# A change to a kernel

A Trainium2 kernel in raw Bass. Each change is traced through the code before it is run; then its result is given, and at the end why.

## The inputs

From the reference program:

~~~python
kernel_name = 'mk_gnn_resnorm_d2_gnn_r32_e8f6f0'
~~~

The reference program's inputs, by name, type and shape:

~~~text
x: float32 [512, 256]
src: int32 [16384]
dst: int32 [16384]
edge_attr_512: float32 [16384, 512]
L0_gnn_m0_w: float32 [512, 256]
L0_gnn_m0_b: float32 [256]
L0_gnn_m1_w: float32 [256, 256]
L0_gnn_m1_b: float32 [256]
L0_gnn_m2_w: float32 [256, 256]
L0_gnn_m2_b: float32 [256]
L0_gnn_d0_w: float32 [256, 1024]
L0_gnn_d0_b: float32 [1024]
L0_gnn_d1_w: float32 [1024, 1024]
L0_gnn_d1_b: float32 [1024]
L0_gnn_d2_w: float32 [1024, 256]
L0_gnn_d2_b: float32 [256]
L0_gnn_ln1_g: float32 [256]
L0_gnn_ln1_b: float32 [256]
L0_gnn_ln2_g: float32 [256]
L0_gnn_ln2_b: float32 [256]
L1_gnn_Wq: float32 [256, 256]
L1_gnn_Wk: float32 [256, 256]
L1_gnn_Wv: float32 [256, 256]
L1_gnn_O_w: float32 [256, 256]
L1_gnn_O_b: float32 [256]
L1_gnn_ln1_w: float32 [256]
L1_gnn_ln1_b: float32 [256]
L1_gnn_f1_w: float32 [256, 512]
L1_gnn_f1_b: float32 [512]
L1_gnn_f2_w: float32 [512, 256]
L1_gnn_f2_b: float32 [256]
L1_gnn_ln2_w: float32 [256]
L1_gnn_ln2_b: float32 [256]
L1_gnn_gru_w_ih: float32 [256, 768]
L1_gnn_gru_w_hh: float32 [256, 768]
L1_gnn_gru_b_ih: float32 [768]
L1_gnn_gru_b_hh: float32 [768]
~~~

## The kernel

This version passes the check below. Parts that the changes do not touch are left out, as marked.

~~~python
from contextlib import ExitStack
import concourse.bass as bass
from concourse import mybir
F32 = mybir.dt.float32
F32R = mybir.dt.float32r
BF16 = mybir.dt.bfloat16
FP16 = mybir.dt.float16
I32 = mybir.dt.int32
ALU = mybir.AluOpType
ACT = mybir.ActivationFunctionType
AX_X = mybir.AxisListType.X
P = 128
N = 512
H = 256
E = 16384
EIN = 512
D = 1024
HEADS = 8
DH = H // HEADS
BLK = 512
TB = BLK // P
NBLK = E // BLK
KE = EIN // P
KH = H // P
KD = D // P
NC = N // P
# ... lines 27 to 33 stand in the diff
                  ("t_ln1_w", KH), ("t_ln1_b", KH), ("f1_b", 4), ("t_ln2_w", KH), ("t_ln2_b", KH)):
    COLS[_name] = (_at, _n)
    _at += _n
NCOLS = _at
ROWS = {}
_at = 0
for _name, _n in (("ln1_g", H), ("ln1_b", H), ("d2_b", H), ("ln2_g", H), ("ln2_b", H), ("O_b", H),
                  ("t_ln1_w", H), ("t_ln1_b", H), ("f2_b", H), ("t_ln2_w", H), ("t_ln2_b", H),
                  ("b_ih", 3 * H), ("b_hh", 3 * H)):
    ROWS[_name] = (_at, _n)
    _at += _n
NROWS = _at
def gnn_kernel(nc, x_rows_d, edges_d, src_d, dst_d, w0_d, w1_d, w2_d, m2b_d, cols_d, rows_d, d0_d, d1_d, d2_d,
               wqk_d, wv_d, wo_d, f1_d, f2_d, wih_d, whh_d, out_d):
    ctx = ExitStack()
    with ctx:
        mem = [ctx]
        def sb(name, shape, dt=F32):
            return mem[0].enter_context(nc.sbuf_tensor(name, shape, dt))
        def sem(name):
            return ctx.enter_context(nc.semaphore(name))
        x_rows = sb("x_rows", [P, NC, H])
        cols = sb("cols", [P, NCOLS])
        d0_w = sb("d0_w", [P, KH, D])
        d1_w = sb("d1_w", [P, KD, D])
        count = sb("count", [P, NC, N])
        ident = sb("ident", [P, P])
        edge_mem = ExitStack()
        mem[0] = edge_mem
# ... lines 63 to 79 left out
        src_hot = sb("src_hot", [P, 2, TB, N], F32R)
        dst_hot = sb("dst_hot", [P, 2, TB, N], BF16)
        pack_hot = sb("pack_hot", [P, 2, TB, 2 * P], BF16)
        iota_i = sb("iota_i", [P, N], I32)
        iota = sb("iota", [P, N], FP16)
        src_i = sb("src_i", [P, E // P], I32)
        dst_i = sb("dst_i", [P, E // P], I32)
        src_f = sb("src_f", [P, E // P])
        dst_f = sb("dst_f", [P, E // P])
        src_far = sb("src_far", [P, E // P])
        src_in = sb("src_in", [P, E // P])
        src_unit = sb("src_unit", [P, E // P])
        packed = w_raw[:, 0:2 * N].bitcast(I32).rearrange("p (r n) -> p r n", r=2)
        part = w_raw[:, 2 * N:4 * N].bitcast(I32).rearrange("p (r n) -> p r n", r=2)
# ... lines 94 to 114 stand in the diff
        h_rows = sb("h_rows", [P, NC, H])
        skip = sb("skip", [P, NC, H])
# ... lines 117 to 142 stand in the diff
            at, _ = COLS[name]
            return cols[:, at + i:at + i + 1]
        def row(name, lo=0, n=None):
            at, size = ROWS[name]
            return rows[:, at + lo:at + lo + (n or size)]
        def row_all(name):
# ... lines 149 to 155 stand in the diff
        idx_step = sem("idx_step")
        x_hi_done, x_lo_done = sem("x_hi_done"), sem("x_lo_done")
        l0_done, l1_done, l2_done = sem("l0_done"), sem("l1_done"), sem("l2_done")
        gelu0, gelu1, gelu2 = sem("gelu0"), sem("gelu1"), sem("gelu2")
        lo0_done, lo1_done, lo2_done = sem("lo0_done"), sem("lo1_done"), sem("lo2_done")
        m2_biased = sem("m2_biased")
        hot_ready, tile_summed = sem("hot_ready"), sem("tile_summed")
        count_out, count_step = sem("count_out"), sem("count_step")
# ... lines 164 to 176 stand in the diff
        def wait(eng, s, value):
            if not isinstance(value, int) or value > 0:
                eng.wait_ge(s, value)
        LEAD = 2
        ROUNDS = (NBLK - LEAD - 2) // WINDOW
        class Iteration:
# ... lines 183 to 185 left out
            def count(self, per_block, more=0):
# ... lines 187 to 195 left out
        def iterations(eng, one):
            for b in range(LEAD):
                one(Iteration(b))
            with eng.Fori(0, ROUNDS) as rnd:
                for j in range(WINDOW):
                    one(Iteration(LEAD + j, rnd))
            for b in range(LEAD + ROUNDS * WINDOW, NBLK + 1):
                one(Iteration(b))
# ... lines 204 to 208 left out
        def _(sp):
            def load_x(b, par, split):
                wait(sp, x_lo_done, split)
                src = edges_d[b] if isinstance(b, int) else edges_d[bass.ds(b, 1)].rearrange("a p n -> p (a n)")
                sp.dma_start(x_raw[:, par].rearrange("p k e -> p (k e)"), src).then_inc(x_loaded[par], 16)
            sp.dma_start(w_raw[:, 0:KE * H], w0_d).then_inc(w_loaded, 16)
            load_x(0, 0, 0)
            sp.dma_start(w_raw[:, KE * H:(KE + KH) * H], w1_d).then_inc(w_loaded, 16)
            sp.dma_start(w_raw[:, (KE + KH) * H:], w2_d).then_inc(w_loaded, 16)
            load_x(1, 1, 0)
            with sp.Fori(0, (NBLK - 2) // 2) as g:
                for par in range(2):
# ... lines 221 to 235 stand in the diff
            pool.memset(ident[:], 0.0).then_inc(ident_zero, 1)
            pool.wait_ge(ident_zero, 1)
            pool.affine_select(out=ident[:], in_=ident[:], compare_op=ALU.not_equal, fill=1.0, base=0,
                               pattern=[[-1, P]], channel_multiplier=1).then_inc(ident_ready, 1)
        @block.scalar
        def _(act):
            act.dma_start(src_i[:], src_d).then_inc(idx_loaded, 16)
            act.dma_start(dst_i[:], dst_d).then_inc(idx_loaded, 16)
            act.dma_start(cols[:], cols_d).then_inc(cols_loaded, 16)
            act.dma_start(m2b[:].rearrange("p a f -> p (a f)"), m2b_d.to_broadcast([P, 2 * H])).then_inc(m2b_loaded, 16)
            act.dma_start(x_rows[:].rearrange("p c f -> p (c f)"), x_rows_d).then_inc(early_loaded, 16)
            act.dma_start(d0_w[:].rearrange("p a b -> p (a b)"), d0_d).then_inc(early_loaded, 16)
            act.dma_start(d1_w[:].rearrange("p a b -> p (a b)"), d1_d).then_inc(early_loaded, 16)
            act.wait_ge(cols_loaded, 16)
            def edge(it):
                if it.has(1):
                    for h in range(2):
                        act.wait_ge(m2_biased, it.count(2, h - 1))
                        wait(act, lo2_done, it.count(2, h - 3))
                        nc.scalar.activation(m2[:, h], m2_in[:, h], ACT.Gelu)
                        wait(act, tile_summed, it.count(4, 2 * h - 6))
                        nc.scalar.activation(m2_hi[:, h], m2_in[:, h], ACT.Gelu).then_inc(gelu2, 1)
                if it.has():
                    for done, lo_done, read, out, out_hi, bank, bias, signal in (
                            (l0_done, lo0_done, l1_done, m0, m0_hi, bank0(it), "m0_b", gelu0),
                            (l1_done, lo1_done, l2_done, m1, m1_hi, bank1(it), "m1_b", gelu1)):
                        for m in range(KH):
                            act.wait_ge(done, it.count(2, m + 1))
                            wait(act, lo_done, it.count(2, m - 1))
                            nc.scalar.activation(out[:, m], ps[:, bank + m], ACT.Gelu, bias=col(bias, m))
                            wait(act, read, it.count(2, 0))
                            nc.scalar.activation(out_hi[:, m], ps[:, bank + m], ACT.Gelu,
                                                 bias=col(bias, m)).then_inc(signal, 1)
                if it.phase == 0 and it.has(1):
                    act.wait_ge(tile_summed, it.count(4, 0))
                    act.wait_ge(count_step, it.windows(8, -7))
                    for r in range(2):
                        nc.scalar.activation(packed[:, r], ps[:, CNT + r], ACT.Copy).then_inc(count_out, 1)
            iterations(act, edge)
            for m in range(KH):
                nc.scalar.activation(sum_T[:, m], ps[:, SUM + m], ACT.Copy, scale=1.0 / 30.0).then_inc(sum_scaled, 1)
            turned = [0]
            def affine(scale=None, bias=None):
                turned[0] += 1
                act.wait_ge(hat_turned, turned[0])
                for k in range(KH):
                    if scale:
                        nc.scalar.activation(act_T[:, k], ps[:, 2 + k], ACT.Identity, bias=col(bias, k),
# ... lines 284 to 296 stand in the diff
                nc.scalar.activation(qk_rows[:, c], ps[:, c % 2], ACT.Copy).then_inc(qkv_out, 1)
# ... lines 298 to 303 stand in the diff
                act.wait_ge(f1_done, m + 1)
                nc.scalar.activation(f1_T[:, m], ps[:, 4 + m], ACT.Relu, bias=col("f1_b", m)).then_inc(f1_relu, 1)
            affine("t_ln2_w", "t_ln2_b")
            for c in range(NC):
                act.wait_ge(rz_ready, c + 1)
                nc.scalar.activation(rz[:, c], rz[:, c], ACT.Sigmoid).then_inc(rz_sig, 1)
                if c:
                    act.wait_ge(cand_ready, c)
                    nc.scalar.activation(cand[:, c - 1], cand[:, c - 1], ACT.Tanh).then_inc(cand_tanh, 1)
            act.wait_ge(cand_ready, NC)
            nc.scalar.activation(cand[:, NC - 1], cand[:, NC - 1], ACT.Tanh).then_inc(cand_tanh, 1)
        @block.vector
        def _(dve):
# ... lines 317 to 321 left out
            def rest_x(par, half, hi):
                dve.wait_ge(x_hi_done, hi)
                ks = slice(2 * half, 2 * half + 2)
                nc.vector.tensor_tensor(x_lo[:, par, ks], x_raw[:, par, ks], x_hi[:, par, ks].bitcast(F32),
                                        ALU.subtract).then_inc(x_lo_done, 1)
            nc.vector.memset(count[:], 0.0).then_inc(count_step, 1)
            for n, (lo, hi) in enumerate((W0, W1, W2)):
                dve.wait_ge(w_loaded, 48)
                nc.vector.tensor_copy(w_hi[:, lo:hi], w_raw[:, lo:hi]).then_inc(w_hi_done, 1)
# ... lines 331 to 333 left out
                nc.vector.tensor_tensor(w_lo[:, lo:hi], w_raw[:, lo:hi], w_hi[:, lo:hi].bitcast(F32),
                                        ALU.subtract).then_inc(w_split, 1)
# ... lines 336 to 344 left out
            nc.vector.tensor_scalar(src_far[:], src_f[:], float(N // 2), None, ALU.is_ge).then_inc(idx_step, 1)
            dve.wait_ge(idx_step, 4)
            nc.vector.scalar_tensor_tensor(src_in[:], src_far[:], -float(N // 2), src_f[:], ALU.mult,
                                           ALU.add).then_inc(idx_step, 1)
            nc.vector.tensor_scalar(src_unit[:], src_far[:], float((1 << PACK_BITS) - 1), 1.0, ALU.mult,
                                    ALU.add).then_inc(idx_step, 1)
            dve.wait_ge(idx_step, 6)
            dve.wait_ge(m2b_loaded, 16)
            def hot(it, t):
                wait(dve, tile_summed, it.count(4, t - 7))
# ... lines 355 to 360 left out
            def rest(it, m, gelu, x, hi, lo, signal, back=0):
                dve.wait_ge(gelu, it.count(2, m + 1 - 2 * back))
                nc.vector.tensor_tensor(lo[:, m], x[:, m], hi[:, m].bitcast(F32), ALU.subtract).then_inc(signal, 1)
            def unpack(it, r):
# ... lines 365 to 370 left out
                for q in range(2):
                    dve.wait_ge(count_step, it.windows(8, 4 * r + q - 6))
                    s = 2 * q + r
                    nc.vector.tensor_tensor(count[:, s], count[:, s], part[:, q], ALU.add).then_inc(count_step, 1)
            def edge(it):
# ... lines 376 to 378 left out
                if it.has(1):
                    for h in range(2):
                        dve.wait_ge(l2_done, it.count(2, h - 1))
                        wait(dve, gelu2, it.count(2, h - 3))
                        nc.vector.tensor_tensor(m2_in[:, h], ps[:, (2 - bank0(it)) + h], m2b[:].rearrange("p a f -> p (a f)"),
                                                ALU.add).then_inc(m2_biased, 1)
                if more:
# ... lines 386 to 388 left out
                    split_x(nxt, None, landed, it.count(2, 0))
                if it.has(1):
                    rest(it, 0, gelu2, m2, m2_hi, m2_lo, lo2_done, 1)
                if more:
                    rest_x(nxt, 0, it.count(1, 2))
# ... lines 394 to 397 left out
                if it.has():
                    rest(it, 0, gelu0, m0, m0_hi, m0_lo, lo0_done)
                    if more:
                        rest_x(nxt, 1, it.count(1, 2))
# ... lines 402 to 409 left out
                    unpack(it, 1)
            iterations(dve, edge)
            for r in range(2):
                unpack(Iteration(NBLK), r)
            steps = [0]
            def link(ins):
# ... lines 416 to 432 stand in the diff
                for _ in range(3):
                    link(nc.vector.tensor_tensor(sq[:, cs], rstd[:, cs], rstd[:, cs], ALU.mult))
# ... lines 435 to 447 stand in the diff
                link(nc.vector.tensor_tensor(h_rows[:], h_rows[:], row_all(bias), ALU.add))
# ... lines 449 to 488 stand in the diff
            link(nc.vector.tensor_reduce(top[:], flat, AX_X, ALU.max))
            nc.vector.tensor_tensor(flat, flat, each_g(top), ALU.subtract).then_inc(scores_ready, 1)
            dve.wait_ge(exp_done, 1)
# ... lines 492 to 535 stand in the diff
        def _(pe):
            def w(n, k, m, part):
                at = ((0, KE, KE + KH)[n] + k) * H
                return part[:, at + m * P:at + (m + 1) * P]
            def passes(a_hi, a_lo, b_hi, b_lo):
                return (a_hi, b_hi), (a_hi, b_lo), (a_lo, b_hi)
            def layer(it, n, bank, hi, lo, chunks, free, free_count, in_ready, in_count, done):
                for m in range(KH):
                    wait(pe, free, it.count(*free_count(m)))
                    for k in range(chunks):
# ... lines 546 to 548 left out
                        ops = passes(w(n, k, m, w_hi), w(n, k, m, w_lo), hi[:, k], lo[:, k])
                        for i, (a, b) in enumerate(ops):
                            last = nc.tensor.matmul(ps[:, bank + m], a, b, start=(k == 0 and i == 0),
                                                    stop=(k == chunks - 1 and i == 2))
                    last.then_inc(done, 1)
            def sum_tile(it, t):
                par = 1 - it.par
                pe.wait_ge(hot_ready, it.count(4, t - 3))
                pe.wait_ge(lo2_done, it.count(2, t // 2 - 1))
# ... lines 558 to 563 left out
                for m in range(KH):
                    for i, part in enumerate((m2_hi, m2_lo)):
                        nc.tensor.matmul(ps[:, SUM + m], part[:, half, at + m * P:at + (m + 1) * P], src_hot[:, par, t],
                                         start=(first and i == 0), stop=(final and i == 1), skip_group_check=True)
                for r in range(2):
                    last = nc.tensor.matmul(ps[:, CNT + r], pack_hot[:, par, t, r * P:(r + 1) * P], dst_hot[:, par, t],
                                            start=(phase == 0 and t == 0), stop=(phase == WINDOW - 1 and t == TB - 1),
                                            skip_group_check=True)
                last.then_inc(tile_summed, 1)
            def messages(it):
                for t in range(TB):
                    h = t // 2
                    if t % 2 == 0:
                        pe.wait_ge(gelu0, it.count(2, h + 1))
                    if t == 0:
                        pe.wait_ge(lo1_done, it.count(2, 2))
                    out = ps[:, bank0(it) + h, (t % 2) * H:(t % 2 + 1) * H]
                    for k in range(KH):
                        e = slice(t * P, (t + 1) * P)
                        at = (KE + KH + k) * H
                        ops = passes(m1_hi[:, k, e], m1_lo[:, k, e], w_hi[:, at:at + H], w_lo[:, at:at + H])
                        for i, (a, b) in enumerate(ops):
                            last = nc.tensor.matmul(out, a, b, start=(k == 0 and i == 0), stop=(k == KH - 1 and i == 2))
                    if t % 2:
                        last.then_inc(l2_done, 1)
            def edge(it):
                if it.has():
                    if it.first():
                        pe.wait_ge(w_split, 1)
                    layer(it, 0, bank0(it), x_hi[:, it.par], x_lo[:, it.par], KE, gelu1, lambda m: (2, m - 1),
                          lambda k: [(x_lo_done, it.count(2, k // 2 + 1))] if k % 2 == 0 else [], None, l0_done)
# ... lines 595 to 597 left out
                if it.has():
                    if it.first():
                        pe.wait_ge(w_split, 3)
                    layer(it, 1, bank1(it), m0_hi, m0_lo, KH, m2_biased, lambda m: (2, m - 1),
                          lambda k: [(lo0_done, it.count(2, k + 1))], None, l1_done)
# ... lines 603 to 605 left out
                if it.has():
                    messages(it)
            iterations(pe, edge)
            def turn(src, k, c, out):
                return nc.tensor.transpose(out, src, ident[:])
            pe.wait_ge(sum_scaled, 2)
            pe.wait_ge(ident_ready, 1)
# ... lines 613 to 619 stand in the diff
                for c in range(NC):
                    hats[0] += 1
                    pe.wait_ge(hat_ready, hats[0])
                    for k in range(KH):
                        last = nc.tensor.transpose(ps[:, 2 + k, c * P:(c + 1) * P], src[:, c, k * P:(k + 1) * P], ident[:])
                last.then_inc(hat_turned, 1)
                acts[0] += KH
                pe.wait_ge(act_ready, acts[0])
            def to_columns(weights, chunks, m, rhs, bank):
                for k in range(chunks):
# ... lines 630 to 656 stand in the diff
                for bank, weights, width in ((c % 2, wqk, 2 * H), (4 + c % 2, wv, H)):
                    for k in range(KH):
# ... lines 659 to 678 stand in the diff
                                     stop=(k == KH - 1))
                for at, wn in ((0, w_ih), (H, w_hh)):
                    for k in range(KH):
                        last = nc.tensor.matmul(ps[:, bank + 1, at:at + H], act_T[:, k, c * P:(c + 1) * P],
                                                wn[:, k, 2 * H:3 * H], start=(k == 0), stop=(k == KH - 1))
                last.then_inc(gru_done, 1)
def kernel(**inputs):
# ... lines 686 to 692 left out
    col_src = {"m0_b": L0 + "m0_b", "m1_b": L0 + "m1_b", "ln1_g": L0 + "ln1_g", "ln1_b": L0 + "ln1_b",
               "d0_b": L0 + "d0_b", "d1_b": L0 + "d1_b", "t_ln1_w": L1 + "ln1_w", "t_ln1_b": L1 + "ln1_b",
               "f1_b": L1 + "f1_b", "t_ln2_w": L1 + "ln2_w", "t_ln2_b": L1 + "ln2_b"}
    row_src = {"ln1_g": L0 + "ln1_g", "ln1_b": L0 + "ln1_b", "d2_b": L0 + "d2_b", "ln2_g": L0 + "ln2_g",
               "ln2_b": L0 + "ln2_b", "O_b": L1 + "O_b", "t_ln1_w": L1 + "ln1_w", "t_ln1_b": L1 + "ln1_b",
               "f2_b": L1 + "f2_b", "t_ln2_w": L1 + "ln2_w", "t_ln2_b": L1 + "ln2_b", "b_ih": L1 + "gru_b_ih",
               "b_hh": L1 + "gru_b_hh"}
    data = [
        ("x_rows", chunked(a["x"])),
        ("edges", np.ascontiguousarray(a["edge_attr_512"].reshape(NBLK, BLK, KE, P).transpose(0, 3, 2, 1)
                                       .reshape(NBLK, P, KE * BLK))),
        ("src", np.ascontiguousarray(a["src"].reshape(E // P, P).T)),
        ("dst", np.ascontiguousarray(a["dst"].reshape(E // P, P).T)),
# ... lines 706 to 708 left out
        ("rows", np.concatenate([a[row_src[n]] for n in ROWS]).reshape(1, NROWS)),
        ("d0", chunked(a[L0 + "d0_w"])), ("d1", chunked(a[L0 + "d1_w"])), ("d2", chunked(a[L0 + "d2_w"])),
# ... lines 711 to 720 left out
~~~

## The check

Each version is built for the chip and then run in the instruction-level simulator with its race detector on. The run must end, and the outputs must be finite and agree with the reference within bounds. A version can fail by a data race, a semaphore race, a deadlock, NaN or inf, wrong values, a read of memory that it has not written, or a refusal by the build. The simulator fills memory that was never written with NaN and refuses most reads of bytes that still belong to an earlier tile. The race detector takes semaphore waits and drains, with what follows from them, as order. Queue order serves between TensorE's matmuls and transposes, except in the row-tile case below; on another engine it does not order a compute instruction's write after an earlier compute instruction's read, whatever the distance. It also counts as data races, when nothing orders them, two engines on one PSUM bank and 32-partition quadrant, reads included; two matmuls from different row tiles of one tiling mode into one bank and quadrant; and two Pool instructions in which different Q7 cores both read or both write the same 16 partitions, the cores being counted from each operand's start partition. A wait on an engine's compute instruction covers its earlier compute instructions. Most reads of SBUF or PSUM bytes last written under another tensor's name are refused, padding included.

## Change 1, to the kernel above

~~~diff
--- before.py
+++ after.py
@@ -27,7 +27,7 @@
 LN_EPS = 1e-5
 WINDOW = 4
 PACK_BITS = 12
-RSQRT_SEED = 0x5F3759DF
+RSQRT_SEED = 0x5F3759DF - (1 << 22)
 COLS = {}
 _at = 0
 for _name, _n in (("m0_b", KH), ("m1_b", KH), ("ln1_g", KH), ("ln1_b", KH), ("d0_b", KD), ("d1_b", KD),
@@ -94,21 +94,11 @@
         edge_mem.close()
         node_mem = ExitStack()
         mem[0] = node_mem
-        d2_w = sb("d2_w", [P, KD, H])
-        wqk = sb("wqk", [P, KH, 2 * H])
-        wv = sb("wv", [P, KH, H])
-        wo = sb("wo", [P, KH, H])
-        f1_w = sb("f1_w", [P, KH, 2 * H])
-        f2_w = sb("f2_w", [P, 4, H])
-        w_ih = sb("w_ih", [P, KH, 3 * H])
-        w_hh = sb("w_hh", [P, KH, 3 * H])
         rows = sb("rows", [P, NROWS])
-        sum_T = sb("sum_T", [P, KH, N])
         res = sb("res", [P, NC, H])
         hat = sb("hat", [P, NC, H])
         stats = sb("stats", [P, NC, 6])
         mean_var = sb("mean_var", [P, NC, 2])
-        var = sb("var", [P, NC])
         half_var = sb("half_var", [P, NC])
         rstd = sb("rstd", [P, NC])
         sq = sb("sq", [P, NC])
@@ -117,26 +107,50 @@
         skip2 = sb("skip2", [P, NC, H])
         xp = sb("xp", [P, NC, H])
         act_T = sb("act_T", [P, KH, N])
-        d0_T = sb("d0_T", [P, KD, N])
-        d1_T = sb("d1_T", [P, KD, N])
+        node_mlp_mem = ExitStack()
+        mem[0] = node_mlp_mem
+        d_T = sb("d_T", [P, 4, N])
+        d0_hi = sb("d0_hi", [P, KD, N], F32R)
+        d0_lo = sb("d0_lo", [P, KD, N], F32R)
+        d1_hi = sb("d1_hi", [P, KD, N], F32R)
+        d1_lo = sb("d1_lo", [P, KD, N], F32R)
+        d1w_hi = sb("d1w_hi", [P, 2, KD, P], F32R)
+        d1w_lo = sb("d1w_lo", [P, 2, KD, P], F32R)
+        d2w_hi = sb("d2w_hi", [P, KD, H], F32R)
+        d2w_lo = sb("d2w_lo", [P, KD, H], F32R)
+        sum_T = d_T[:, 0:KH]
+        d2_w = d0_w[:].rearrange("p k (j n) -> p (k j) n", n=H)
+        node_mlp_mem.close()
+        second_mem = ExitStack()
+        mem[0] = second_mem
+        sb("under_d_T", [P, 4, N])
+        wqk = sb("wqk", [P, KH, 2 * H])
+        wv = sb("wv", [P, KH, H])
+        wo = sb("wo", [P, KH, H])
+        f1_w = sb("f1_w", [P, KH, 2 * H])
+        f2_w = sb("f2_w", [P, 4, H])
+        w_ih = sb("w_ih", [P, KH, 3 * H])
+        w_hh = sb("w_hh", [P, KH, 3 * H])
+        w_rz = sb("w_rz", [P, KH, 2 * H])
         qk_rows = sb("qk_rows", [P, NC, 2 * H])
         v_rows = sb("v_rows", [P, NC, H])
+        prod = sb("prod", [P, 2, HEADS * HEADS * DH])
         probs = sb("probs", [P, NC, HEADS, HEADS])
         top = sb("top", [P, NC * HEADS])
         total = sb("total", [P, NC * HEADS])
         x1 = sb("x1", [P, NC, H])
-        w_rz = sb("w_rz", [P, KH, 2 * H])
         b_rz = sb("b_rz", [P, 2 * H])
         b_n = sb("b_n", [P, 2 * H])
-        rz = d0_T[:, 0:4]
-        gn = d0_T[:, 4:8]
-        cand = d1_T[:, 0:2].rearrange("p a (b f) -> p (a b) f", b=2)
-        f1_T = d1_T[:, 4:8]
-        prod = d0_T[:].rearrange("p (b k) n -> p b (k n)", b=2)
+        rz = sb("rz", [P, NC, 2 * H])
+        gn = sb("gn", [P, NC, 2 * H])
+        cand = sb("cand", [P, NC, H])
+        f1_T = sb("f1_T", [P, 4, N])
+        second_mem.close()
         node_mem.close()
         mem[0] = ctx
         ps = ctx.enter_context(nc.psum_tensor("ps", [P, 8, 512], F32))
         SUM, CNT = 4, 6
+        SUMS = (6, 7)
         def rows2(bank):
             return ps[:, bank:bank + 2, :].rearrange("p b (c f) -> p (b c) f", c=2)
         def col(name, i):
@@ -149,7 +163,8 @@
             return row(name).rearrange("p (a f) -> p a f", a=1).to_broadcast([P, NC, H])
         x_loaded = [sem("x_loaded0"), sem("x_loaded1")]
         w_loaded, m2b_loaded, idx_loaded = sem("w_loaded"), sem("m2b_loaded"), sem("idx_loaded")
-        cols_loaded, early_loaded, late_loaded = sem("cols_loaded"), sem("early_loaded"), sem("late_loaded")
+        cols_loaded, early_loaded, rows_loaded = sem("cols_loaded"), sem("early_loaded"), sem("rows_loaded")
+        d2_loaded, second_loaded = sem("d2_loaded"), sem("second_loaded")
         iota_ready, iota_cast = sem("iota_ready"), sem("iota_cast")
         ident_zero, ident_ready = sem("ident_zero"), sem("ident_ready")
         w_hi_done, w_split = sem("w_hi_done"), sem("w_split")
@@ -164,13 +179,18 @@
         sum_scaled, sum_turned = sem("sum_scaled"), sem("sum_turned")
         hat_ready, hat_turned, act_ready = sem("hat_ready"), sem("hat_turned"), sem("act_ready")
         skip_ready = sem("skip_ready")
-        d0_done, d0_gelu, d1_done, d1_gelu, d2_done = (sem(n) for n in ("d0_done", "d0_gelu", "d1_done", "d1_gelu", "d2_done"))
+        d0_done, d1_done, d2_done = sem("d0_done"), sem("d1_done"), sem("d2_done")
+        gelu_out, gelu_split = sem("gelu_out"), sem("gelu_split")
+        d1w_hi_done, d1w_split = sem("d1w_hi_done"), sem("d1w_split")
+        d2w_hi_done, d2w_split = sem("d2w_hi_done"), sem("d2w_split")
         qkv_done, qkv_out = sem("qkv_done"), sem("qkv_out")
         scores_ready, exp_done = sem("scores_ready"), sem("exp_done")
-        x1_ready, gathered = sem("x1_ready"), sem("gathered")
+        prod_ready, prod_summed, score_read = sem("prod_ready"), sem("prod_summed"), sem("score_read")
+        x1_out, x1_ready, gathered = sem("x1_out"), sem("x1_ready"), sem("gathered")
+        rz_weights = sem("rz_weights")
         o_done, f1_done, f1_relu, f2_done = sem("o_done"), sem("f1_done"), sem("f1_relu"), sem("f2_done")
         gru_done, rz_ready, rz_sig = sem("gru_done"), sem("rz_ready"), sem("rz_sig")
-        cand_ready, cand_tanh = sem("cand_ready"), sem("cand_tanh")
+        gn_ready, cand_ready, cand_tanh = sem("gn_ready"), sem("cand_ready"), sem("cand_tanh")
         out_ready, out_stored = sem("out_ready"), sem("out_stored")
         dve_step = sem("dve_step")
         block = ctx.enter_context(nc.Block())
@@ -221,15 +241,17 @@
                     load_x(g * 2 + (2 + par), par, g * 4 + (2 + 2 * par))
             sp.wait_ge(tile_summed, E // P)
             sp.wait_ge(count_step, 1 + 8 * (NBLK // WINDOW))
-            sp.dma_start(rows[:], rows_d.to_broadcast([P, NROWS])).then_inc(late_loaded, 16)
-            for dst, src in ((d2_w, d2_d), (wqk, wqk_d), (wv, wv_d), (wo, wo_d), (f1_w, f1_d), (f2_w, f2_d),
-                             (w_ih, wih_d), (w_hh, whh_d)):
-                sp.dma_start(dst[:].rearrange("p a b -> p (a b)"), src).then_inc(late_loaded, 16)
+            sp.dma_start(rows[:], rows_d.to_broadcast([P, NROWS])).then_inc(rows_loaded, 16)
+            sp.wait_ge(d0_done, KD)
+            sp.dma_start(d2_w, d2_d.rearrange("p (a b) -> p a b", b=H)).then_inc(d2_loaded, 16)
+            sp.wait_ge(d1_done, KD)
+            for dst, src in ((wqk, wqk_d), (wv, wv_d), (w_ih, wih_d), (w_hh, whh_d), (wo, wo_d), (f1_w, f1_d), (f2_w, f2_d)):
+                sp.dma_start(dst[:].rearrange("p a b -> p (a b)"), src).then_inc(second_loaded, 16)
             for c in range(NC):
                 sp.wait_ge(out_ready, c + 1)
                 sp.dma_start(out_d[c], hat[:, c]).then_inc(out_stored, 16)
             sp.wait_ge(out_stored, 16 * NC)
-        LATE = 16 * 9
+        SECOND = 16 * 7
         @block.gpsimd
         def _(pool):
             pool.iota(iota_i[:], [[1, N]], base=0, channel_multiplier=0).then_inc(iota_ready, 1)
@@ -284,13 +306,31 @@
                                              scale=col(scale, k)).then_inc(act_ready, 1)
                     else:
                         nc.scalar.activation(act_T[:, k], ps[:, 2 + k], ACT.Copy).then_inc(act_ready, 1)
+            def round_d1w(m):
+                if m >= 2:
+                    act.wait_ge(d1_done, m - 1)
+                nc.scalar.activation(d1w_hi[:, m % 2], d1_w[:, :, m * P:(m + 1) * P], ACT.Copy).then_inc(d1w_hi_done, 1)
+            def gelu_split_out(i, bank, bias, hi):
+                if i >= 4:
+                    act.wait_ge(gelu_split, i - 3)
+                nc.scalar.activation(d_T[:, i % 4], ps[:, bank], ACT.Gelu, bias=bias)
+                nc.scalar.activation(hi, ps[:, bank], ACT.Gelu, bias=bias).then_inc(gelu_out, 1)
+            act.wait_ge(early_loaded, 48)
+            round_d1w(0)
+            round_d1w(1)
             affine("ln1_g", "ln1_b")
             for m in range(KD):
                 act.wait_ge(d0_done, m + 1)
-                nc.scalar.activation(d0_T[:, m], ps[:, 4 + m % 4], ACT.Gelu, bias=col("d0_b", m)).then_inc(d0_gelu, 1)
+                gelu_split_out(m, 4 + m % 4, col("d0_b", m), d0_hi[:, m])
             for m in range(KD):
                 act.wait_ge(d1_done, m + 1)
-                nc.scalar.activation(d1_T[:, m], ps[:, m % 4], ACT.Gelu, bias=col("d1_b", m)).then_inc(d1_gelu, 1)
+                gelu_split_out(KD + m, m % 4, col("d1_b", m), d1_hi[:, m])
+                if m + 2 < KD:
+                    round_d1w(m + 2)
+                if m in (3, 4):
+                    act.wait_ge(d2_loaded, 16)
+                    ks = slice((m - 3) * 4, (m - 3) * 4 + 4)
+                    nc.scalar.activation(d2w_hi[:, ks], d2_w[:, ks], ACT.Copy).then_inc(d2w_hi_done, 1)
             affine()
             for c in range(NC):
                 act.wait_ge(qkv_done, c + 1)
@@ -298,6 +338,9 @@
                 nc.scalar.activation(v_rows[:, c], ps[:, 4 + c % 2, 0:H], ACT.Copy).then_inc(qkv_out, 1)
             act.wait_ge(scores_ready, 1)
             nc.scalar.activation(probs[:], probs[:], ACT.Exp, scale=float(DH) ** -0.5).then_inc(exp_done, 1)
+            for i in range(NC - 1):
+                act.wait_ge(prod_summed, NC + i)
+                nc.scalar.activation(x1[:, i], ps[:, SUMS[(i + 1) % 2], 0:H], ACT.Copy).then_inc(x1_out, 1)
             affine()
             affine("t_ln1_w", "t_ln1_b")
             for m in range(4):
@@ -416,17 +459,9 @@
                 steps[0] += 1
                 ins.then_inc(dve_step, 1)
                 dve.wait_ge(dve_step, steps[0])
-            def norm_stats(src, chunks=range(NC)):
-                cs = slice(chunks[0], chunks[-1] + 1)
-                for c in chunks:
-                    ins = nc.vector.bn_stats(stats[:, c], src[:, c])
-                link(ins)
-                for c in chunks:
-                    ins = nc.vector.bn_aggr(mean_var[:, c], stats[:, c])
-                link(ins)
-                link(nc.vector.tensor_scalar(var[:, cs], mean_var[:, cs, 1], LN_EPS, None, ALU.add))
-                nc.vector.tensor_scalar(half_var[:, cs], var[:, cs], 0.5, None, ALU.mult)
-                link(nc.vector.tensor_scalar(sq[:, cs].bitcast(I32), var[:, cs].bitcast(I32), 1, None,
+            def root(cs):
+                link(nc.vector.tensor_scalar(half_var[:, cs], mean_var[:, cs, 1], LN_EPS, 0.5, ALU.add, ALU.mult))
+                link(nc.vector.tensor_scalar(sq[:, cs].bitcast(I32), half_var[:, cs].bitcast(I32), 1, None,
                                              ALU.logical_shift_right))
                 link(nc.vector.tensor_scalar(rstd[:, cs].bitcast(I32), sq[:, cs].bitcast(I32), -1.0, float(RSQRT_SEED),
                                              ALU.mult, ALU.add))
@@ -435,13 +470,24 @@
                     link(nc.vector.tensor_tensor(sq[:, cs], sq[:, cs], half_var[:, cs], ALU.mult))
                     link(nc.vector.scalar_tensor_tensor(rstd[:, cs], sq[:, cs], 1.5, rstd[:, cs], ALU.subtract, ALU.mult,
                                                         reverse0=True))
+            def moments(chunks):
+                for c in chunks:
+                    ins = nc.vector.bn_aggr(mean_var[:, c], stats[:, c])
+                link(ins)
+                root(slice(chunks[0], chunks[-1] + 1))
             def normed(src, out, c):
                 return nc.vector.tensor_scalar(out[:, c], src[:, c], mean_var[:, c, 0:1], rstd[:, c:c + 1],
                                                ALU.subtract, ALU.mult)
-            def norm(src):
-                norm_stats(src)
+            def norm(done, product, add):
                 for c in range(NC):
-                    normed(src, hat, c).then_inc(hat_ready, 1)
+                    dve.wait_ge(done, c + 1)
+                    link(nc.vector.tensor_tensor(res[:, c], product[:, c], add[:, c], ALU.add))
+                    ins = nc.vector.bn_stats(stats[:, c], res[:, c])
+                link(ins)
+                moments(range(NC))
+                for c in range(NC):
+                    normed(res, hat, c).then_inc(hat_ready, 1)
+                hats[0] += NC
             def rows_after(weight, bias, add):
                 dve.wait_ge(hat_ready, hats[0])
                 link(nc.vector.tensor_tensor(h_rows[:], hat[:], row_all(weight), ALU.mult))
@@ -449,40 +495,77 @@
                 if add:
                     link(nc.vector.tensor_tensor(skip[:], h_rows[:], row_all(add), ALU.add))
             hats = [0]
+            def rest_d1w(m):
+                dve.wait_ge(d1w_hi_done, m + 1)
+                nc.vector.tensor_tensor(d1w_lo[:, m % 2], d1_w[:, :, m * P:(m + 1) * P], d1w_hi[:, m % 2].bitcast(F32),
+                                        ALU.subtract).then_inc(d1w_split, 1)
+            def rest_gelu(i, hi, lo):
+                dve.wait_ge(gelu_out, i + 1)
+                nc.vector.tensor_tensor(lo, d_T[:, i % 4], hi.bitcast(F32), ALU.subtract).then_inc(gelu_split, 1)
             dve.wait_ge(early_loaded, 48)
-            dve.wait_ge(sum_turned, 1)
-            link(nc.vector.tensor_tensor(res[:], x_rows[:], rows2(0), ALU.add))
-            norm(res)
-            hats[0] += NC
-            dve.wait_ge(late_loaded, LATE)
+            norm(sum_turned, rows2(0), x_rows)
+            rest_d1w(0)
+            dve.wait_ge(rows_loaded, 16)
             rows_after("ln1_g", "ln1_b", "d2_b")
-            link(nc.vector.tensor_tensor(skip2[:], x_rows[:], row_all("ln2_b"), ALU.add))
-            nc.vector.tensor_tensor(w_rz[:], w_ih[:, :, 0:2 * H], w_hh[:, :, 0:2 * H], ALU.add)
-            link(nc.vector.tensor_tensor(b_rz[:], row("b_ih", 0, 2 * H), row("b_hh", 0, 2 * H), ALU.add))
-            dve.wait_ge(d2_done, 1)
-            link(nc.vector.tensor_tensor(res[:], rows2(4), skip[:], ALU.add))
-            norm_stats(res)
-            for c in range(NC):
-                ins = normed(res, hat, c)
-            link(ins)
-            link(nc.vector.tensor_tensor(hat[:], hat[:], row_all("ln2_g"), ALU.mult))
-            link(nc.vector.tensor_tensor(res[:], hat[:], skip2[:], ALU.add))
-            norm_stats(res)
-            for c in range(NC):
+            for m in range(KD):
+                rest_gelu(m, d0_hi[:, m], d0_lo[:, m])
+                if m == 0:
+                    rest_d1w(1)
+                if m == 1:
+                    link(nc.vector.tensor_tensor(skip2[:], x_rows[:], row_all("ln2_b"), ALU.add))
+            for m in range(KD):
+                rest_gelu(KD + m, d1_hi[:, m], d1_lo[:, m])
+                if m + 2 < KD:
+                    rest_d1w(m + 2)
+                if m in (3, 4):
+                    dve.wait_ge(d2w_hi_done, m - 2)
+                    ks = slice((m - 3) * 4, (m - 3) * 4 + 4)
+                    nc.vector.tensor_tensor(d2w_lo[:, ks], d2_w[:, ks], d2w_hi[:, ks].bitcast(F32),
+                                            ALU.subtract).then_inc(d2w_split, 1)
+            for c in range(NC):
+                one = slice(c, c + 1)
+                dve.wait_ge(d2_done, c + 1)
+                link(nc.vector.tensor_tensor(res[:, c], rows2(4)[:, c], skip[:, c], ALU.add))
+                link(nc.vector.bn_stats(stats[:, c], res[:, c]))
+                moments([c])
+                link(nc.vector.scalar_tensor_tensor(res[:, c], res[:, c], mean_var[:, c, 0:1], row("ln2_g"),
+                                                    ALU.subtract, ALU.mult))
+                link(nc.vector.scalar_tensor_tensor(res[:, c], res[:, c], rstd[:, one], skip2[:, c], ALU.mult, ALU.add))
+                link(nc.vector.bn_stats(stats[:, c], res[:, c]))
+                moments([c])
                 normed(res, xp, c).then_inc(hat_ready, 1)
             hats[0] += NC
             dve.wait_ge(hat_ready, hats[0])
             link(nc.vector.tensor_tensor(skip[:], xp[:], row_all("O_b"), ALU.add))
             pairs = [P, HEADS, HEADS, DH]
-            for c in range(NC):
+            SPLIT = NC - 1
+            def score_products(c):
                 dve.wait_ge(qkv_out, 2 * c + 2)
+                if c >= 2:
+                    dve.wait_ge(prod_summed, c - 1)
                 q = qk_rows[:, c, 0:H].rearrange("p (h a d) -> p h a d", h=HEADS, a=1).to_broadcast(pairs)
                 k = qk_rows[:, c, H:2 * H].rearrange("p (a g d) -> p a g d", a=1, g=HEADS).to_broadcast(pairs)
-                view = prod[:, c % 2].rearrange("p (h g d) -> p h g d", h=HEADS, g=HEADS)
-                link(nc.vector.tensor_tensor(view, q, k, ALU.mult))
-                nc.vector.tensor_reduce(probs[:, c], view, AX_X, ALU.add).then_inc(dve_step, 1)
-                steps[0] += 1
-            dve.wait_ge(dve_step, steps[0])
+                view = prod[:, c % 2].rearrange("p (d h g) -> p h g d", h=HEADS, g=HEADS)
+                ins = nc.vector.tensor_tensor(view, q, k, ALU.mult)
+                if c < SPLIT:
+                    ins.then_inc(prod_ready, 1)
+                else:
+                    link(ins)
+            def score_sums(c):
+                dve.wait_ge(prod_summed, c + 1)
+                part_sums = ps[:, SUMS[c % 2], 0:H].rearrange("p (d r) -> p r d", d=4)
+                nc.vector.tensor_reduce(probs[:, c].rearrange("p h g -> p (h g)"), part_sums, AX_X,
+                                        ALU.add).then_inc(score_read, 1)
+            score_products(0)
+            score_products(1)
+            score_sums(0)
+            score_products(2)
+            score_sums(1)
+            score_products(3)
+            link(nc.vector.tensor_reduce(probs[:, 3].rearrange("p h g -> p (h g)"),
+                                         prod[:, 1].rearrange("p (d r) -> p r d", d=DH), AX_X, ALU.add))
+            score_sums(2)
+            dve.wait_ge(score_read, SPLIT)
             flat = probs[:].rearrange("p c h g -> p (c h) g")
             def each_g(t):
                 return t[:].rearrange("p (r a) -> p r a", a=1).to_broadcast([P, NC * HEADS, HEADS])
@@ -492,44 +575,61 @@
             link(nc.vector.tensor_reduce(total[:], flat, AX_X, ALU.add))
             link(nc.vector.reciprocal(total[:], total[:]))
             link(nc.vector.tensor_tensor(flat, flat, each_g(total), ALU.mult))
-            for c in range(NC):
-                sm = probs[:, c].rearrange("p h (a g) -> p h a g", a=1).to_broadcast([P, HEADS, DH, HEADS])
-                v = v_rows[:, c].rearrange("p (a g d) -> p a d g", a=1, g=HEADS).to_broadcast([P, HEADS, DH, HEADS])
-                view = prod[:, c % 2].rearrange("p (h d g) -> p h d g", h=HEADS, d=DH)
-                link(nc.vector.tensor_tensor(view, sm, v, ALU.mult))
-                nc.vector.tensor_reduce(x1[:, c].rearrange("p (h d) -> p h d", h=HEADS), view, AX_X,
-                                        ALU.add).then_inc(x1_ready, 1)
-            dve.wait_ge(gathered, 1)
-            dve.wait_ge(x1_ready, NC)
-            for c in range(NC):
-                nc.vector.tensor_tensor(hat[:, c], x1[:, c], rows2(0)[:, c], ALU.mult).then_inc(hat_ready, 1)
+            for c in range(SPLIT):
+                dve.wait_ge(prod_summed, max(SPLIT, SPLIT + c - 1))
+                sm = probs[:, c].rearrange("p h (g a) -> p g h a", a=1).to_broadcast(pairs)
+                v = v_rows[:, c].rearrange("p (g a d) -> p g a d", a=1, g=HEADS).to_broadcast(pairs)
+                nc.vector.tensor_tensor(prod[:, c % 2].rearrange("p (g h d) -> p g h d", h=HEADS, g=HEADS), sm, v,
+                                        ALU.mult).then_inc(prod_ready, 1)
+            dve.wait_ge(prod_summed, SPLIT + 2)
+            sm = probs[:, 3].rearrange("p h (a g) -> p h a g", a=1).to_broadcast([P, HEADS, DH, HEADS])
+            v = v_rows[:, 3].rearrange("p (a g d) -> p a d g", a=1, g=HEADS).to_broadcast([P, HEADS, DH, HEADS])
+            view = prod[:, 1].rearrange("p (h d g) -> p h d g", h=HEADS, d=DH)
+            link(nc.vector.tensor_tensor(view, sm, v, ALU.mult))
+            nc.vector.tensor_reduce(x1[:, 3].rearrange("p (h d) -> p h d", h=HEADS), view, AX_X,
+                                    ALU.add).then_inc(x1_ready, 1)
+            dve.wait_ge(x1_ready, 1)
+            dve.wait_ge(x1_out, SPLIT)
+            for c in range(NC):
+                dve.wait_ge(gathered, 1)
+                nc.vector.tensor_tensor(hat[:, c], x1[:, c], ps[:, c, 0:H], ALU.mult).then_inc(hat_ready, 1)
             hats[0] += NC
-            dve.wait_ge(o_done, 1)
-            link(nc.vector.tensor_tensor(res[:], rows2(4), skip[:], ALU.add))
-            norm(res)
-            hats[0] += NC
+            dve.wait_ge(second_loaded, SECOND)
+            nc.vector.tensor_tensor(w_rz[:], w_ih[:, :, 0:2 * H], w_hh[:, :, 0:2 * H], ALU.add).then_inc(rz_weights, 1)
+            nc.vector.tensor_tensor(b_rz[:], row("b_ih", 0, 2 * H), row("b_hh", 0, 2 * H), ALU.add)
+            nc.vector.tensor_copy(b_n[:, 0:H], row("b_ih", 2 * H, H))
+            link(nc.vector.tensor_copy(b_n[:, H:2 * H], row("b_hh", 2 * H, H)))
+            norm(o_done, rows2(4), skip)
             rows_after("t_ln1_w", "t_ln1_b", "f2_b")
-            dve.wait_ge(f2_done, 1)
-            link(nc.vector.tensor_tensor(res[:], rows2(0), skip[:], ALU.add))
-            norm(res)
-            hats[0] += NC
+            norm(f2_done, rows2(0), skip)
             rows_after("t_ln2_w", "t_ln2_b", None)
-            for c in range(NC):
+            def gates_in(c):
                 dve.wait_ge(gru_done, c + 1)
-                nc.vector.tensor_tensor(rz[:, c], ps[:, 2 * (c % 2)], b_rz[:], ALU.add).then_inc(rz_ready, 1)
-                nc.vector.tensor_tensor(gn[:, c, 0:H], ps[:, 2 * (c % 2) + 1, 0:H], row("b_ih", 2 * H, H), ALU.add)
-                link(nc.vector.tensor_tensor(gn[:, c, H:2 * H], ps[:, 2 * (c % 2) + 1, H:2 * H], row("b_hh", 2 * H, H),
-                                             ALU.add))
+                bank = 2 * (c % 2)
+                nc.vector.tensor_tensor(rz[:, c], ps[:, bank], b_rz[:], ALU.add).then_inc(rz_ready, 1)
+                nc.vector.tensor_tensor(gn[:, c], ps[:, bank + 1], b_n[:], ALU.add).then_inc(gn_ready, 1)
+            def candidate_in(c):
+                dve.wait_ge(gn_ready, c + 1)
                 dve.wait_ge(rz_sig, c + 1)
                 link(nc.vector.tensor_tensor(gn[:, c, H:2 * H], gn[:, c, H:2 * H], rz[:, c, 0:H], ALU.mult))
                 nc.vector.tensor_tensor(cand[:, c], gn[:, c, 0:H], gn[:, c, H:2 * H], ALU.add).then_inc(cand_ready, 1)
-            for c in range(NC):
+            def gru_out(c):
                 dve.wait_ge(cand_tanh, c + 1)
+                nc.vector.tensor_tensor(gn[:, c, 0:H], xp[:, c], cand[:, c], ALU.add)
                 link(nc.vector.tensor_tensor(res[:, c], h_rows[:, c], cand[:, c], ALU.subtract))
                 link(nc.vector.tensor_tensor(res[:, c], res[:, c], rz[:, c, H:2 * H], ALU.mult))
-                link(nc.vector.tensor_tensor(res[:, c], res[:, c], cand[:, c], ALU.add))
-                link(nc.vector.tensor_tensor(res[:, c], res[:, c], xp[:, c], ALU.add))
-            norm_stats(res)
+                link(nc.vector.tensor_tensor(res[:, c], res[:, c], gn[:, c, 0:H], ALU.add))
+                nc.vector.bn_stats(stats[:, c], res[:, c]).then_inc(dve_step, 1)
+                steps[0] += 1
+            for i in range(NC + 2):
+                if i < NC:
+                    gates_in(i)
+                if 1 <= i < NC + 1:
+                    candidate_in(i - 1)
+                if i >= 2:
+                    gru_out(i - 2)
+            dve.wait_ge(dve_step, steps[0])
+            moments(range(NC))
             for c in range(NC):
                 normed(res, hat, c).then_inc(out_ready, 1)
         @block.tensor
@@ -613,7 +713,7 @@
             for c in range(NC):
                 for m in range(KH):
                     last = nc.tensor.transpose(rows2(0)[:, c, m * P:(m + 1) * P], sum_T[:, m, c * P:(c + 1) * P], ident[:])
-            last.then_inc(sum_turned, 1)
+                last.then_inc(sum_turned, 1)
             hats = [0]
             acts = [0]
             def turn_rows(src):
@@ -630,27 +730,43 @@
                     last = nc.tensor.matmul(ps[:, bank], weights[:, k, m * P:(m + 1) * P], rhs[:, k], start=(k == 0),
                                             stop=(k == chunks - 1))
                 return last
-            def to_rows(lhs, chunks, weights, bank):
+            def to_rows(lhs, chunks, weights, bank, done):
                 for c in range(NC):
                     for k in range(chunks):
                         last = nc.tensor.matmul(rows2(bank)[:, c], lhs[:, k, c * P:(c + 1) * P], weights[:, k],
                                                 start=(k == 0), stop=(k == chunks - 1))
-                return last
+                    last.then_inc(done, 1)
             turn_rows(hat)
             pe.wait_ge(early_loaded, 48)
             for m in range(KD):
                 if m >= 4:
-                    pe.wait_ge(d0_gelu, m - 3)
+                    pe.wait_ge(gelu_out, m - 3)
                 to_columns(d0_w, KH, m, act_T, 4 + m % 4).then_inc(d0_done, 1)
-            pe.wait_ge(d0_gelu, KD)
             for m in range(KD):
                 if m >= 4:
-                    pe.wait_ge(d1_gelu, m - 3)
-                to_columns(d1_w, KD, m, d0_T, m % 4).then_inc(d1_done, 1)
-            pe.wait_ge(d1_gelu, KD)
-            pe.wait_ge(late_loaded, LATE)
-            to_rows(d1_T, KD, d2_w, 4).then_inc(d2_done, 1)
+                    pe.wait_ge(gelu_out, KD + m - 3)
+                pe.wait_ge(d1w_split, m + 1)
+                for k in range(KD):
+                    if m == 0:
+                        pe.wait_ge(gelu_split, k + 1)
+                    ops = passes(d1w_hi[:, m % 2, k], d1w_lo[:, m % 2, k], d0_hi[:, k], d0_lo[:, k])
+                    for i, (a, b) in enumerate(ops):
+                        last = nc.tensor.matmul(ps[:, m % 4], a, b, start=(k == 0 and i == 0),
+                                                stop=(k == KD - 1 and i == 2))
+                last.then_inc(d1_done, 1)
+            pe.wait_ge(d2w_split, 2)
+            for c in range(NC):
+                for k in range(KD):
+                    if c == 0:
+                        pe.wait_ge(gelu_split, KD + k + 1)
+                    e = slice(c * P, (c + 1) * P)
+                    ops = passes(d1_hi[:, k, e], d1_lo[:, k, e], d2w_hi[:, k], d2w_lo[:, k])
+                    for i, (a, b) in enumerate(ops):
+                        last = nc.tensor.matmul(rows2(4)[:, c], a, b, start=(k == 0 and i == 0),
+                                                stop=(k == KD - 1 and i == 2))
+                last.then_inc(d2_done, 1)
             turn_rows(xp)
+            pe.wait_ge(second_loaded, SECOND)
             for c in range(NC):
                 if c >= 2:
                     pe.wait_ge(qkv_out, 2 * c - 2)
@@ -659,20 +775,40 @@
                         last = nc.tensor.matmul(ps[:, bank, 0:width], act_T[:, k, c * P:(c + 1) * P], weights[:, k],
                                                 start=(k == 0), stop=(k == KH - 1))
                 last.then_inc(qkv_done, 1)
+            for i in range(2 * (NC - 1)):
+                pe.wait_ge(prod_ready, i + 1)
+                if i in (2, 3, 4):
+                    pe.wait_ge(score_read, i - 1)
+                if i == 5:
+                    pe.wait_ge(x1_out, 1)
+                c = i % (NC - 1)
+                for j in range(HEADS):
+                    last = nc.tensor.matmul(ps[:, SUMS[i % 2], 0:H], ident[:], prod[:, c % 2, j * H:(j + 1) * H],
+                                            start=(j == 0), stop=(j == HEADS - 1))
+                last.then_inc(prod_summed, 1)
             pe.wait_ge(count_step, 1 + 8 * (NBLK // WINDOW))
-            pe.wait_ge(x1_ready, NC)
-            to_rows(count, NC, x1, 0).then_inc(gathered, 1)
+            for s in range(NC):
+                if s < NC - 1:
+                    pe.wait_ge(x1_out, s + 1)
+                else:
+                    pe.wait_ge(x1_ready, 1)
+                for c in range(NC):
+                    last = nc.tensor.matmul(ps[:, c, 0:H], count[:, s, c * P:(c + 1) * P], x1[:, s], start=(s == 0),
+                                            stop=(s == NC - 1))
+            last.then_inc(gathered, 1)
             turn_rows(hat)
-            to_rows(act_T, KH, wo, 4).then_inc(o_done, 1)
+            to_rows(act_T, KH, wo, 4, o_done)
             turn_rows(hat)
             for m in range(4):
                 to_columns(f1_w, KH, m, act_T, 4 + m).then_inc(f1_done, 1)
             pe.wait_ge(f1_relu, 4)
-            to_rows(f1_T, 4, f2_w, 0).then_inc(f2_done, 1)
+            to_rows(f1_T, 4, f2_w, 0, f2_done)
             turn_rows(hat)
+            pe.wait_ge(rz_weights, 1)
             for c in range(NC):
                 if c >= 2:
-                    pe.wait_ge(cand_ready, c - 1)
+                    pe.wait_ge(rz_ready, c - 1)
+                    pe.wait_ge(gn_ready, c - 1)
                 bank = 2 * (c % 2)
                 for k in range(KH):
                     nc.tensor.matmul(ps[:, bank], act_T[:, k, c * P:(c + 1) * P], w_rz[:, k], start=(k == 0),
~~~

### Trace

1. The hunks in diff order.
 - The seed drops by 1<<22.
 - The node buffers are re-laid out: `node_mlp_mem` holds d_T, d0_hi/lo, d1_hi/lo, d1w_*, d2w_*, and `second_mem` reuses those bytes. `sum_T` becomes a slice of d_T, and `d2_w` becomes a view of d0_w. `SUMS` is banks 6 and 7.
 - Semaphores: late_loaded splits into rows/d2/second, and gelu_out, gelu_split, prod_*, score_read, x1_out, rz_weights and gn_ready are new.
 - SP: DMAs are staged behind d0_done and d1_done.
 - ACT: weight rounding, doubled Gelu and x1 evacuation.
 - DVE: `root`, `moments`, a per-chunk `norm`, the splits, attention products and GRU stages.
 - PE: sum_turned is signalled per chunk, `to_rows` signals per chunk, d1 and d2 run three passes, and identity matmuls sum prod.

2. Does the new seed still give a reciprocal root? The shift now acts on half_var, whose exponent is one lower, so its bits are smaller by 1<<23 and the shifted value by 1<<22. The product with -1 is then larger by 1<<22, and the new seed removes exactly that. The half_var used in the iteration is still 0.5*(var+eps). This closes.

3. Does it fit?
 - Persistent: 4096 + 144 + 8192 + 32768 + 8192 + 512 = 53904 bytes per partition.
 - Node part: rows 17408, res and hat 8192, small ones 176, h_rows/skip/skip2/xp 16384, act_T 4096, giving 46256.
 - MLP part: 8192 + 4*16384 + 4*8192 = 106496.
 - Second part: 8192 + 28672 + 4096 + 8192 + 4096 + 16384 + 1024 + 256 + 4096 + 4096 + 8192 + 8192 + 4096 + 8192 = 107776.
 - Largest total: 207936, against about 208 KiB, leaving about 4,900 bytes. It fits.

4. Is anything in second_mem written too early? The seven weight loads cover offsets 8 to 36 KiB, which is d0_hi and part of d0_lo. SP waits `d1_done, KD`, and the d1 matmuls are the last readers. qk_rows, v_rows and prod lie over d1_hi/d1_lo; ACT writes qk_rows after qkv_done, a PE instruction later than the d2 matmuls. prod follows qkv_out. rz, gn, cand and f1_T over d2w_* come later still. Each is written under its own name before its read.

5. Does the d2 load into d0_w race? `sp.wait_ge(d0_done, KD)` comes first, and d0_w is read only by the eight `to_columns(d0_w...)` groups. The view `"p k (j n) -> p (k j) n"` is [P, 8, 256] over 8192 bytes, matching d2. ACT waits d2_loaded before rounding it. Closed.

6. Does ACT writing d1w_hi right after the edge loop hit live edge data? Its last edge iteration waits tile_summed, which covers PE reads. The DVE may still be unpacking `packed`/`part` in w_raw, whose placement stands in omitted lines. Nothing printed shows an overlap, so no verdict rests there.

7. Gelu ring: for i = 4, `act.wait_ge(gelu_split, 1)` guards d_T slot 0. At i = 0, sum_T in slot 0 was read by the PE transposes, which precede d0_done. d1w slot m%2: round_d1w(2) waits d1_done 1, and ACT has already waited gelu_split for earlier indices. `rest_d1w(2)` follows d1w_hi_done 3, itself behind d1_done 1. Both slots are guarded.

8. Identity sums in banks 6 and 7: i = 2 waits score_read 1, i = 3 waits 2, i = 4 waits 3, i = 5 waits x1_out 1. For i = 3, c = 0 goes to bank 7, and ACT copies x1[0] from SUMS[1] = bank 7 after prod_summed 4. i = 5 reuses bank 7 after x1_out 1. Bank 6 at i = 4 was last read by score_sums(2), covered by score_read 3. These exchanges hold whole banks per group.

9. Now the first per-chunk handover. PE:
 `for c in range(NC): for m in range(KH): last = nc.tensor.transpose(rows2(0)[:, c, m * P:(m + 1) * P], ...)` and then, now inside the c loop, `last.then_inc(sum_turned, 1)`.
 DVE, through `norm(sum_turned, rows2(0), x_rows)`:
 `dve.wait_ge(done, c + 1)` and `tensor_tensor(res[:, c], product[:, c], add[:, c], ALU.add)`.
 Which bank is each chunk in? `rows2(bank)` rearranges `"p b (c f) -> p (b c) f"` with c=2, so a bank of 512 floats holds two chunks of 256. Chunk 0 is bank 0 columns 0..255, chunk 1 is bank 0 columns 256..511, and chunks 2 and 3 are bank 1.

10. First trip: after PE's second transpose sum_turned is 1. DVE passes `wait_ge(sum_turned, 1)` and reads bank 0, all 128 partitions. PE goes straight to c=1 and writes bank 0 on all 128 partitions. Does any wait separate them? Between c=0 and c=1 PE has none; DVE asks only for 1, while chunk 1's transposes are covered by 2. The pair is unordered. The Trainium skill's PSUM page says that TensorE writing and VectorE reading one bank and quadrant collide even on disjoint columns, and that guarding must go by bank, not address. c=2 against 3 in bank 1 repeats it.

11. Could `early_loaded` or the `link` waits hide this? `dve.wait_ge(early_loaded, 48)` concerns DMAs only, and `link` orders DVE against itself. Before the change, a single sum_turned after all eight transposes gave the order.

12. The same pattern recurs: d2_done per c with `rows2(4)[:, c]` read at c+1 while PE accumulates chunk c+1 in the same bank; `norm(o_done, rows2(4), skip)`; `norm(f2_done, rows2(0), skip)`. By contrast `messages` signals l2_done only when `t % 2`, once per full bank.

13. Weighing: arithmetic, space and the aliased buffers hold as far as printed. The bank sharing at sum_turned comes first in program order, exists on every schedule as an unordered pair, and needs no omitted line. The forecast is a PSUM bank conflict between PE transposes for chunk 1 and the DVE add for chunk 0, reported as a data race.

Verdict before the run: it fails with a data race (chance of passing: 4 in 100).

### Result

The version failed with a data race.

~~~text
PsumBankConflict: PSUM bank conflict (core 0): DVE READ(ps) and the earlier PE WRITE(ps) both use PSUM bank 0, partitions 0-31, and nothing orders them: the earlier instruction is PE instruction #2692 and engine DVE is only synchronized with PE instructions through #2690.
Prior Instruction I-2734 :  PE Matmult out=[dt.float32@ps_set+384:[[4096, 128], [1, 128]]] in=[dt.float32@ident_set:[[128, 128], [1, 128]], dt.float32@d_T_set+640:[[2048, 128], [1, 128]]] start_tensor_calc=True stop_tensor_calc=True is_transpose=True tile_size=(128, 128) tile_position=(0, 0)  update:S[sum_turned]++1
Current Instruction I-1197 : DVE TensorTensor wait:S[sum_turned]>=1 out=[dt.float32@res_set:[[1024, 128], [1, 256]]] in=[dt.float32@ps_set:[[4096, 128], [1, 256]], dt.float32@x_rows_set:[[1024, 128], [1, 256]]] op=AluOpType.add  update:S[dve_step]++1
~~~

## Trying a fix

Steps 9, 10 and 12: DVE I-1197 waits `sum_turned>=1`, covering PE #2690; PE #2692, writing chunk 1, shares bank 0. Waits must cover bank pairs. Likewise, `hat_ready` releases `turn_rows(hat)` into banks 2 and 3 before DVE reads gathered chunks there; banks 4 and 5 avoid this.

~~~diff
--- before.py
+++ after.py
@@ -481,5 +481,5 @@
             def norm(done, product, add):
                 for c in range(NC):
-                    dve.wait_ge(done, c + 1)
+                    dve.wait_ge(done, 2 * (c // 2) + 2)
                     link(nc.vector.tensor_tensor(res[:, c], product[:, c], add[:, c], ALU.add))
                     ins = nc.vector.bn_stats(stats[:, c], res[:, c])
@@ -525,5 +525,5 @@
             for c in range(NC):
                 one = slice(c, c + 1)
-                dve.wait_ge(d2_done, c + 1)
+                dve.wait_ge(d2_done, 2 * (c // 2) + 2)
                 link(nc.vector.tensor_tensor(res[:, c], rows2(4)[:, c], skip[:, c], ALU.add))
                 link(nc.vector.bn_stats(stats[:, c], res[:, c]))
@@ -593,5 +593,5 @@
             for c in range(NC):
                 dve.wait_ge(gathered, 1)
-                nc.vector.tensor_tensor(hat[:, c], x1[:, c], ps[:, c, 0:H], ALU.mult).then_inc(hat_ready, 1)
+                nc.vector.tensor_tensor(hat[:, c], x1[:, c], ps[:, c + 2 * (c // 2), 0:H], ALU.mult).then_inc(hat_ready, 1)
             hats[0] += NC
             dve.wait_ge(second_loaded, SECOND)
@@ -794,5 +794,5 @@
                     pe.wait_ge(x1_ready, 1)
                 for c in range(NC):
-                    last = nc.tensor.matmul(ps[:, c, 0:H], count[:, s, c * P:(c + 1) * P], x1[:, s], start=(s == 0),
+                    last = nc.tensor.matmul(ps[:, c + 2 * (c // 2), 0:H], count[:, s, c * P:(c + 1) * P], x1[:, s], start=(s == 0),
                                             stop=(s == NC - 1))
             last.then_inc(gathered, 1)
~~~

Chunks 0 and 1 wait for 2, chunks 2 and 3 for 4, so every shared bank is finished before DVE reads it; PE signals all four without waiting on DVE, so no deadlock arises. Gathered chunks use banks 0, 1, 4 and 5, whose earlier ACT reads precede `x1_out`. Space is unchanged. The remaining risk is a fault after the first stop, in the aliased edge buffers or the numerics. Chance of passing: 83 in 100.

The patched version passed the check.

The clean run confirms the two bank-pair waits together with the moved gather; neither was tested alone, and nothing ran on a chip. The patch cures the fault, giving up the overlap of an even chunk's add with its odd partner's PE work. PE could instead signal once per bank, as `messages` does. The forecast's "without waiting on DVE" is false for `d2_done`: `pe.wait_ge(gelu_split, KD + k + 1)` comes first, safely, since DVE increments it earlier.

## Why change 1 failed

The deciding rule, in the Trainium skill's PSUM page and the check, is that two engines need ordering per bank and quadrant, even on disjoint columns. Before the change, one increment followed all eight transposes, and the gather lay in banks 0 and 1, which `turn_rows` does not write.

A chip would be harmed where the accesses overlap: that page reports `PSUM_COLLISION` and wrong read data.

The trace in hindsight. The forecast was right; steps 9 and 10 decided it. Step 4 is false in "rz, gn, cand and f1_T over d2w_*": rz occupies bytes 79104 to 87296 of the shared region, wholly inside d1w_hi and d1w_lo, since d2w_hi starts at 90112. The order argued there still holds, as the d1 matmuls precede it. The totals in step 3 recount correctly. Step 6 rested on left-out lines. The trace missed the gather's banks 2 and 3 being overwritten by `turn_rows(hat)`. That pair and the three recurrences in step 12 are likely faults, as no run showed them, and the patched version has none of them. Its clean run also settles the doubt of step 6 over the edge buffers, since the allocations are unchanged, and the seed change.

To carry over. When one completion signal after a whole PSUM result is split into one per chunk, map each chunk to its bank, and check that the producer's next write is in another bank or 32-partition quadrant than the one the consumer may already read, or that a wait orders the two; repeat this for every later writer released by the consumer's own per-chunk signal.
